# A change to a kernel

A Trainium2 kernel in raw Bass. Each change is traced through the code before it is run; then its result is given, and at the end why.

## The inputs

From the reference program:

~~~python
kernel_name = 'mk_adj_resnorm_d2_adj_r2_a765ba'
_drawn_inputs = setup_inputs
def setup_inputs(seed: int=0):
    np.random.seed(seed)
    _w = jnp.asarray
    def _rec_inputs():
        import jax
        import jax.numpy as jnp
        _gk = jax.random.key(seed)
        x = -0.0005207 + 1.001 * jax.random.normal(jax.random.fold_in(_gk, 1), (2048, 256), jnp.float32)
        _w = (1.0 + jnp.arange(2048, dtype=jnp.float32)) ** (-0.5)
        _w = _w / _w.mean()
        _pij = jnp.clip(0.00195312 * _w[:, None] * _w[None, :], 0.0, 1.0)
        _a = jax.random.uniform(jax.random.fold_in(_gk, 2), (2048, 2048)) < _pij
        adj = _a.astype(jnp.int32)
        return (x, adj)
    x, adj = _rec_inputs()
    def _L0_gnn_setup():
        import jax, jax.numpy as jnp
        import numpy as np
        HEAD_SIZE = 8
        QK_DIM = 256
        V_DIM = 256
        N = 2048
        ATT_DIM = QK_DIM // HEAD_SIZE
        SCALE = ATT_DIM ** (-0.5)
        NEG_FILL = jnp.float32(-9000000000000000.0)
        key = jax.random.key(seed)
        k1, k2, k3, k4 = jax.random.split(key, 4)
        x1 = jax.random.normal(k1, (N, QK_DIM), dtype=jnp.float32)
        x2 = jax.random.normal(k2, (N, QK_DIM), dtype=jnp.float32)
        v = jax.random.normal(k3, (N, V_DIM), dtype=jnp.float32)
        adj = jax.random.randint(k4, (N, N), 0, 2, dtype=jnp.int32)
        return {'x1': x1, 'x2': x2, 'v': v, 'adj': adj}
    _L0_gnn_all = _L0_gnn_setup()
    _L0_gnn_in = {k: v for k, v in _L0_gnn_all.items() if k in ('x2', 'v')}
    del _L0_gnn_all
    def _L1_gnn_setup():
        import jax, jax.numpy as jnp
        import numpy as np
        B, IN_F, OUT_F, H = (1024, 256, 256, 8)
        D = OUT_F // H
        key = jax.random.key(seed)
        ks = jax.random.split(key, 4)
        x = jax.random.normal(ks[0], (B, IN_F), dtype=jnp.float32)
        W_w = jax.random.normal(ks[1], (OUT_F, IN_F), dtype=jnp.float32) * (1.0 / np.sqrt(IN_F))
        W_b = jnp.zeros((OUT_F,), dtype=jnp.float32)
        a = jax.random.normal(ks[2], (2 * D, 1), dtype=jnp.float32) * 0.1
        adj = jax.random.randint(ks[3], (B, B), 0, 2, dtype=jnp.int32)
        return {'x': x, 'adj': adj, 'W_w': W_w, 'W_b': W_b, 'a': a}
    _L1_gnn_all = _L1_gnn_setup()
    _L1_gnn_in = {k: v for k, v in _L1_gnn_all.items() if k in ('W_w', 'W_b', 'a')}
    del _L1_gnn_all
    return {'x': x, 'adj': adj, 'L0_gnn_x2': _L0_gnn_in['x2'], 'L0_gnn_v': _L0_gnn_in['v'], 'L1_gnn_W_w': _L1_gnn_in['W_w'], 'L1_gnn_W_b': _L1_gnn_in['W_b'], 'L1_gnn_a': _L1_gnn_in['a']}
def setup_inputs(seed=0):
    import zlib
    import numpy as np
    out = dict(_drawn_inputs(seed))
    spreads = {'L1_gnn_W_b': (0.0, 0.1)}
    factors = {}
    for name, (base, spread) in spreads.items():
        noise = np.random.default_rng([zlib.crc32(name.encode()), seed]).standard_normal(out[name].shape)
        drawn = base * np.exp(spread * noise) if base else spread * noise
        out[name] = jnp.asarray(drawn.astype(out[name].dtype))
    for name, factor in factors.items():
        out[name] = (out[name] * factor).astype(out[name].dtype)
    return out
~~~

## The kernel

This version passes the check below. Parts that the changes do not touch are left out, as marked.

~~~python
from contextlib import ExitStack
import concourse.bass as bass
from concourse import mybir
F32 = mybir.dt.float32
BF16 = mybir.dt.bfloat16
I32 = mybir.dt.int32
I16 = mybir.dt.int16
ALU = mybir.AluOpType
ACT = mybir.ActivationFunctionType
AX_X = mybir.AxisListType.X
ts = bass.ts
P = 128
H = 8
SLOPE = 0.2
EPS = 1e-5
NEG0 = 9000000000000000.0
NEG1 = 1000000000.0
STEPS = (1 + 3 * H + 5, 1 + 5 * H + 8)
ELU_AT = 1 + 5 * H + 1
BIG = 2.0 ** 100
TINY = 1e-30
TOP = 8
RUN = 16
RING = (24, 44)
TURNED = 24
WEIGHTED = (3, 10)
PLACES_AHEAD = 64
CHUNKS = (16, 8, 6, 5, 5, 4, 4, 4, 4, 4, 3, 3, 3, 3, 3, 3)
SEGS = (16,) + (8,) * 2 + (4,) * 7 + (2,) * 6
BIG_TILE = 0
GROUPS = ((1,), (0,), (10, 11, 12, 13), (6, 7, 8, 9), (4, 5), (2, 3), (14, 15))
KEEP = (24, 0, 16, 16, 24, 24, 16)
BIG_GROUP = 1
REACH = (32, 128, 32, 32, 32, 32, 32)
RUN_ON = 10
AHEAD = 1.5
FORESIGHT = 0.1
V_FIRST = 15
LATER = {"rows": 2.0, "sign": 20.0, "norm": 0.5, ("gather", 0): 2.0, ("weigh", 0): -20.0, ("sums", 0): 2.0, ("turn", 0): 1.0, ("fill", 0): 5.0,
         "turn_pens": 0.5, "evac": 20.0, ("back", 1): 0.5, "elu": 1.0, "emit": 2.0}
class Steps:
    def __init__(self, eng, sem, base=0):
        self.eng, self.sem, self.base, self.n = eng, sem, base, 0
    def did(self, ins):
        ins.then_inc(self.sem, 1)
        self.n += 1
    def wait(self, but=0):
        if self.base + self.n - but > 0:
            self.eng.wait_ge(self.sem, self.base + self.n - but)
class Plan:
    def __init__(self):
        self.order = [t for g in GROUPS for t in g]
        self.k0, self.q0, self.C, self.c_first, self.first = [], [], [], {}, {}
        q = k = 0
        for g in GROUPS:
            self.k0.append(k)
            self.q0.append(q)
            c = 0
            for t in g:
                self.c_first[t], self.first[t] = c, q + c
                c += CHUNKS[t]
            self.C.append(c)
            q += c
            k += len(g)
        self.n_chunks = q
        self.batches, self.batch0, self.batch_of, self.reports = {}, {}, {}, []
        for layer in range(2):
            for g in range(len(GROUPS)):
                self.batch0[layer, g] = len(self.reports)
                ends = [self.c_first[t] + CHUNKS[t] for t in GROUPS[g]]
                pairs, c = [], 0
                while c < self.C[g]:
                    q = self.q0[g] + c
                    m = 2 if c + 1 < self.C[g] and q % RING[layer] != RING[layer] - 1 else 1
                    pairs.append((c, m))
                    for j in range(m):
                        self.batch_of[layer, q + j] = len(self.reports)
                    self.reports.append(layer == 0 or c % 8 == 6 or any(c < e <= c + m for e in ends))
                    c += m
                self.batches[layer, g] = pairs
        self.batch0[2, 0] = len(self.reports)
        self.pieces = {}
        i = 0
        for g in range(len(GROUPS)):
            self.pieces[g] = []
            for t in GROUPS[g]:
                for c in range(0, CHUNKS[t], 8):
                    self.pieces[g].append((self.order.index(t), i, c, min(8, CHUNKS[t] - c)))
                    i += 1
        self.n_pieces = i
        self.quads = {}
        for g in range(len(GROUPS)):
            quads, c = [], 0
            while c < self.C[g]:
                q = self.q0[g] + c
                m = min(4, self.C[g] - c, TURNED - q % TURNED)
                quads.append((q, m))
                c += m
            self.quads[g] = quads
        self.pens_at, at = [], 0
        for x in REACH:
            self.pens_at.append((at, at + P + 2 * x))
            at += 2 * P + 3 * x
        self.pens_width = at
        self.pen_turns = [[(0, 1)] if 2 * P + 3 * x <= 512 else [(0,), (1,)] for x in REACH]
    def reporting(self, b):
        return b + self.reports[b:].index(True)
    def reports_by(self, b):
        return sum(self.reports[:self.reporting(b) + 1])
    def weighed_into(self, b):
        n0 = self.batch0[1, 0]
        return b % WEIGHTED[0] if b < n0 else (b - n0) % WEIGHTED[1]
    def place_before(self, b):
        return max([i for i in range(b) if self.weighed_into(i) == self.weighed_into(b)], default=None)
    def behind(self, q):
        return sum(self.q0[g] + self.C[g] + RUN_ON <= q for g in range(len(GROUPS)))
    def pieces_by(self, g):
        return sum(len(self.pieces[i]) for i in range(g + 1))
    def group_of_k(self, k):
        return [g for g in range(len(GROUPS)) if self.k0[g] <= k][-1]
    def group_of_q(self, q):
        return [g for g in range(len(GROUPS)) if self.q0[g] <= q][-1]
    def tile_in_group(self, g, c):
        return [i for i, t in enumerate(GROUPS[g]) if self.c_first[t] <= c][-1]
    def found_by(self, q):
        g = self.group_of_q(q)
        if g == BIG_GROUP:
            return g + (q - self.q0[g]) // 4 + 1
        return g + 1 + (3 if g > BIG_GROUP else 0)
    def ended_in(self, layer, g, i):
        c0, m = self.batches[layer, g][i]
        return [self.k0[g] + j for j, t in enumerate(GROUPS[g]) if c0 < self.c_first[t] + CHUNKS[t] <= c0 + m]
class Order:
    def __init__(self):
        self.stages, self.last = {}, {}
    def put(self, engine, time, rank, stage, *after, lag=0.15, holds=None, frees=None):
        after = {a for a in after if a}
        rank += LATER.get(stage[:2], LATER.get(stage[0], 0.0))
        if stage[0] in self.last:
            after.add(self.last[stage[0]])
        self.last[stage[0]] = stage
        self.stages[stage] = (engine, time, rank, after, lag, holds, frees)
    def chains(self, followers):
        open_ends = {stage: len(followers.get(stage, [])) for stage in self.stages}
        done = [stage for stage, n in open_ends.items() if n == 0]
        chain = {}
        for stage in done:
            engine, time, _, after, lag, _, _ = self.stages[stage]
            chain[stage] = time + max((chain[f] + (0.0 if self.stages[f][0] == engine else lag) for f in followers.get(stage, [])), default=0.0)
            for a in after:
                open_ends[a] -= 1
                if open_ends[a] == 0:
                    done.append(a)
        return chain
    def flat(self):
        followers, missing, ready = {}, {}, {}
        for stage, (_, _, _, after, _, _, _) in self.stages.items():
# ... lines 158 to 165 left out
        for stage, n in missing.items():
# ... lines 167 to 169 left out
        def earliest(stage):
            holds = self.stages[stage][5]
            return max(ready[stage], free[holds]) if holds else ready[stage]
# ... lines 173 to 192 left out
def all_stages(plan):
    NG, NK, NQ = len(GROUPS), len(plan.order), plan.n_chunks
    o = Order()
    put = o.put
    parts_of = [4 if SEGS[t] > 4 else 2 for t in plan.order]
    where = [(layer, g, i) for layer in range(2) for g in range(NG) for i in range(len(plan.batches[layer, g]))]
    def last_rows(k):
        return ("rows", k, parts_of[k] - 1, parts_of[k])
    def piece(i):
        return [p for g in range(NG) for p in plan.pieces[g] if p[1] == i][0]
    def listed(q):
        g = plan.group_of_q(q)
        return ("find_big", (q - plan.q0[g]) // 4 * 4 + 3) if g == BIG_GROUP else ("find", g)
    def turned(layer, q):
        if layer:
            return ("choose", q)
        return [("copy_edges", a, m) for g in range(NG) for a, m in plan.quads[g] if a <= q < a + m][0]
    def last_pens(name, g):
        return (name, g, len(plan.pen_turns[g]) - 1)
    def scored(b):
        _, g, i = where[b]
        return ("score", 0, g, i // 2 * 2)
    def last_sums(layer, k):
        return ("sums",) + [w for w in where if w[0] == layer and k in plan.ended_in(*w)][0]
    def list_stages(g):
        n, k0, rank = len(GROUPS[g]), plan.k0[g], g - AHEAD
# ... lines 219 to 246 left out
                put("DVE", 0.62, rank, ("find_big", c), ("copy_big", c))
    def gather_stages(layer, g):
        for q in range(plan.q0[g], plan.q0[g] + plan.C[g]):
            after = [("weigh",) + where[plan.batch_of[layer, q - RING[layer]]]] if q >= RING[layer] else []
            if layer == 0:
                after += [listed(q), ("mean_v", 3) if q >= V_FIRST else None]
            else:
                after += [("store", NK - 1), ("weigh",) + where[len(where) // 2 - 1], ("back", 1, plan.behind(q) - 1) if plan.behind(q) else None]
            put("POOL", 1.25, 100 * layer + g, ("gather", layer, q), *after, lag=2.5)
    def edge_stages(layer, g):
        n, rank = layer * NG + g, 100 * layer + g
        early = rank - (1.3 if layer else 0.3)
        b0, nb = plan.batch0[layer, g], len(plan.batches[layer, g])
        last = ("weigh",) + where[b0 + nb - 1]
        if layer == 0:
            m, k0 = len(GROUPS[g]), plan.k0[g]
            put("POOL", 0.6 * m, rank - 0.5, ("left_1", g), ("x", g), ("queries", g - 2, len(plan.batches[0, g - 2]) - 1) if g >= 2 else None)
            put("POOL", 0.6 * m, rank - 0.5, ("left_2", g), ("left_1", g))
            for i, (c0, m) in enumerate(plan.batches[0, g]):
                put("PE", 0.36 * m, rank, ("queries", g, i), ("left_2", g), ("move", g), scored(b0 + i - 2) if b0 + i >= 2 else None)
            for i in range(0, nb, 2):
                some = plan.batches[0, g][i:i + 2]
                c = some[-1][0] + some[-1][1]
                put("DVE", 0.62 * sum(m for _, m in some) + 0.05, rank, ("score", 0, g, i), ("queries", g, i + len(some) - 1), ("gather", 0, plan.q0[g] + c - 1),
                    ("turn", 0, g - 2) if g >= 2 else None)
            scores = o.last["score"]
        else:
            put("DVE", 0.65, early, ("score", 1, g), ("add_src", g), ("gather", 1, (plan.q0[g] + plan.C[g] - 1) | 1), ("turn",) + divmod(n - 2, NG))
            scores = ("score", 1, g)
        for q, m in plan.quads[g] if layer == 0 else []:
            put("PE", 0.1 * m + 0.15, rank + 0.5, ("turn_edges", q, m), ("move", g), holds="pt")
            before = ("sums",) + where[plan.batch_of[0, q + m - 1 - TURNED]] if q + m > TURNED else None
            put("ACT", 0.13 * m + 0.1, rank + 0.5, ("copy_edges", q, m), ("turn_edges", q, m), before, frees="pt")
        one_before = bank_before(plan, n)
        put("PE", 0.7, early, ("turn", layer, g), scores, one_before and ("weigh",) + where[one_before - 1], listed(NQ - 1) if n == NG - 1 else None)
        put("DVE", 2.0 if g == BIG_GROUP else 1.4, early, ("scan", layer, g), ("turn", layer, g), last_pens("copy_pens", g), ("exp",) + divmod(n - 1, NG) if n else None)
        put("ACT", 0.35, early, ("exp", layer, g), ("scan", layer, g), ("back",) + divmod(n - 1, NG) if n else None)
        put("PE", 0.5, early, ("back", layer, g), ("exp", layer, g))
        for i, (c0, m) in enumerate(plan.batches[layer, g]):
            b = b0 + i
            had = plan.place_before(b)
            put("DVE", 0.34 * m, rank - 0.1, ("weigh", layer, g, i), ("back", layer, g), ("sums",) + where[plan.reporting(had)] if had is not None else None)
            firsts = [plan.k0[g] + j for j, t in enumerate(GROUPS[g]) if c0 <= plan.c_first[t] < c0 + m]
            for k in firsts:
                before = layer * NK + k - 2
                put("ACT", 0.3, rank - 0.5, ("diagonal", layer, k), ("filled", g), (("norm" if before < NK + 1 else "norm_a"), (before - 1) % NK) if before >= 1 else None)
                free = ("norm" if before < NK else "norm_a", before % NK) if before >= 0 else None
                put("PE", 0.6, rank - 0.2, ("fill", layer, k), ("diagonal", layer, k), ("copy_mean", layer), free)
            put("PE", 0.62 * m, rank - 0.1, ("sums", layer, g, i), ("weigh", layer, g, i), turned(layer, plan.q0[g] + c0 + m - 1), *[("fill", layer, k) for k in firsts])
    def tile_stages(layer, k, rank):
        end = last_sums(layer, k)
        if layer == 0:
            put("DVE", 1.2, rank - 0.2, ("norm", k), end, ("x", plan.group_of_k(k)), ("normed", k - 4) if k >= 4 else None)
            put("ACT", 1.0, rank - 0.3, ("spread_of", k), ("norm", k), ("project", k - 2) if k >= 2 else None)
            put("POOL", 1.1 if ends_layer(k) else 1.4, rank - 0.3, ("shift", k), ("spread_of", k))
            put("DVE" if ends_layer(k) else "ACT", 0.4 if ends_layer(k) else 0.65, rank - 0.3, ("normed", k), ("shift", k))
            bank = None if k == NK - 1 else "pt"
            put("PE", 0.75, rank - 0.2, ("turn_norm", k), ("normed", k), scored(len(plan.reports) // 2 - 1) if bank is None else None, holds=bank)
            put("ACT", 0.9, rank - 0.3, ("copy_norm", k), ("turn_norm", k), ("project", k - 2) if k >= 2 else None, frees=bank)
            put("PE", 1.7 if k < 8 else 2.25, rank - 0.2, ("project", k), ("copy_norm", k), None if bank is None else ("evac", k - 1) if k else ("copy_big", CHUNKS[BIG_TILE] - 1))
            put("ACT", 0.7, rank - 0.3, ("evac", k), ("project", k), ("store", k - 2) if k >= 2 else None)
            put("SP", 0.5, rank - 2, ("store", k), ("evac", k), lag=2.2)
            g = plan.group_of_k(k)
            if k == plan.k0[g] + len(GROUPS[g]) - 1:
                put("POOL", 0.7, rank - 0.3, ("spread", g), ("evac", k))
        else:
            put("DVE", 0.7, rank - 0.2, ("norm_a", k), end, ("emit", k - 4) if k >= 4 else ("normed", NK - 4 + k))
            put("ACT", 0.9, rank - 0.3, ("elu", k), ("norm_a", k), ("norm_b", k - 2) if k >= 2 else None)
            put("DVE", 1.05, rank - 0.2, ("norm_b", k), ("elu", k))
            put("ACT", 1.0, rank - 0.3, ("spread_of_b", k), ("norm_b", k))
            if k % 2:
                put("ACT", 0.5, rank - 0.3, ("guess", k // 2), ("spread_of_b", k))
                put("DVE", 0.8, rank - 0.3, ("refine", k // 2), ("guess", k // 2))
            put("ACT", 0.65, rank - 0.3, ("emit", k), ("refine", k // 2), ("out", k - 2) if k >= 2 else None)
            put("SP", 0.5, rank - 2, ("out", k), ("emit", k), lag=2.2)
# ... lines 322 to 354 left out
def ends_layer(k):
    return k >= len(CHUNKS) - len(GROUPS[-1])
def bank_of(n):
    return 1 if n >= len(GROUPS) - 1 and (n - len(GROUPS) + 1) % 2 == 0 else 0
def bank_before(plan, n):
    same = [i for i in range(n) if bank_of(i) == bank_of(n)]
    return plan.batch0[divmod(same[-1] + 1, len(GROUPS))] if same else 0
def general_pass(nc, block, x, xT, adj, kT, v, wT, w_b, a, out, sdT_dram, needed, out_stored, seen):
    N, C = x.shape
    D = C // H
    NT = N // P
    NB = N // 512
    SCALE = float(D) ** -0.5
    with ExitStack() as ctx:
        def sb(name, shape, dt=F32):
            return ctx.enter_context(nc.sbuf_tensor(name, shape, dt))
        def psum(name, shape):
            return ctx.enter_context(nc.psum_tensor(name, shape, F32))
        def sem(name):
            return ctx.enter_context(nc.semaphore(name))
# ... lines 375 to 382 left out
        fill = sb("fill", [P, N])
# ... lines 384 to 411 left out
        S = [{n: sem(f"{n}{layer}") for n in names} for layer in range(2)]
# ... lines 413 to 636 left out
def edge_pass(nc, block, x, adj, kv, w_nat, wT, w_b, a, out, table, needed, out_stored):
    seen = {}
    N, C = x.shape
    D = C // H
    NT = N // P
    D1 = D + 1
    CV = H * D1
    CG = CV + H
    CX = CG + H
    SCALE = float(D) ** -0.5
    plan = Plan()
    NG = len(GROUPS)
    MAXG = max(len(g) for g in GROUPS)
    MAXK = max(KEEP)
    M0 = TOP * SEGS[BIG_TILE] * 2
    with ExitStack() as ctx:
        def sb(name, shape, dt=F32):
            return ctx.enter_context(nc.sbuf_tensor(name, shape, dt))
        def psum(name, shape):
            return ctx.enter_context(nc.psum_tensor(name, shape, F32))
        def sem(name):
            return ctx.enter_context(nc.semaphore(name))
# ... lines 659 to 732 left out
        ring = sb("e_ring", [P, RING[0], C + CV])
# ... lines 734 to 742 left out
        weighted_0 = sb("e_weighted", [P, WEIGHTED[0], 2 * CV])
        left_flat = left[:].rearrange("p a b k c -> p (a b k c)")
        weighted = [weighted_0[:, i, :] for i in range(WEIGHTED[0])] + [left_flat[:, C + i * 2 * CV:C + (i + 1) * 2 * CV] for i in range(WEIGHTED[1] - WEIGHTED[0])]
        rden = sb("e_rden", [P, H])
        y = sb("e_y", [P, 4, C])
        below_zero = left[:, 0, 0, 0, :]
        elu = prod[:, 0, :].rearrange("p (i c) -> p i c", c=C)
# ... lines 750 to 769 left out
        softmax = [pc, pl]
        place_banks = [pl, pj]
        S = {}
        def s(name):
            if name not in S:
                S[name] = sem("e_" + name)
            return S[name]
# ... lines 777 to 783 left out
        for stage in stages:
# ... lines 785 to 787 left out
            elif stage[0] == "turn_src":
                turns_before[stage], src_turns_before[stage] = u, u_src
                u_src += 1
        def turn_bank_free(eng, stage):
            at_least(eng, "turns_copied", turns_before[stage])
            at_least(eng, "src_added", src_turns_before[stage])
        def edges_turned(q):
            return [turns_before[st] for st in turns_before if st[0] == "turn_edges" and st[1] <= q < st[1] + st[2]][0]
        def pens_turned(g):
            return turns_before["turn_pens", g, len(plan.pen_turns[g]) - 1]
        def sel(q):
            return sel_rows[:, q * P:(q + 1) * P]
        def landing(layer, q):
            return ring_loaded[q % RING[0] if layer == 0 else q % RING[1] // 2]
        def arrived(eng, layer, q):
            if layer == 0:
                eng.wait_ge(landing(0, q), 16 * (q // RING[0] + 1))
            else:
                before = len([i for i in range(plan.n_chunks) if i % RING[0] == q % RING[1] // 2])
                eng.wait_ge(landing(1, q), 16 * before + 32 * (q // RING[1] + 1))
        def at_least(eng, name, n):
            if n > 0:
                eng.wait_ge(s(name), n)
        def lens(g):
            return len(GROUPS[g]), plan.k0[g], plan.q0[g], plan.C[g]
        def pens_at(g, i):
            at = plan.pens_at[g][i]
            return at, at + P + (2 - i) * REACH[g]
        def width(g):
            return 3 if g == BIG_GROUP else KEEP[g] + 3
        def selection(layer, q, m):
            if layer and q < PLACES_AHEAD:
                return search[:, q:q + m, :]
            at = q - PLACES_AHEAD if layer else q % TURNED
            return sel_edges[:, at:at + m, :]
        def codes_in(ap):
            return ap.bitcast(I16).rearrange("p (n e) -> p n e", e=2)[:, :, 0]
        def upper(ap):
            return ap.bitcast(BF16).rearrange("p k (c e) -> p k c e", e=2)[:, :, :, 1]
        def norm_bank(k):
            return pq[1] if k == NT - 1 else pt
        def row_bank(k):
            return pq[0] if k == NT - 1 else pj
        def by_head(ap):
            return ap.rearrange("p (h d) -> p h d", d=D)
        @block.sync
        def _(sp):
            def load_adj(k):
                t = plan.order[k]
                if k >= 2:
                    sp.wait_ge(s("sgn_ready"), k - 1)
                sp.dma_start(adj_tile[:, k % 2, :], adj[t * P:(t + 1) * P, :]).then_inc(adj_loaded[k % 2], 16)
            def load_x(g):
                n, k0, _, _ = lens(g)
                t0 = GROUPS[g][0]
                sp.dma_start(xres[:, k0:k0 + n, :], x[t0 * P:(t0 + n) * P, :].rearrange("(t p) c -> p t c", p=P)).then_inc(x_loaded[g], 16)
# ... lines 844 to 880 left out
        def _(pool):
# ... lines 882 to 889 left out
            nc.gpsimd.affine_select(out=ident[:], in_=ident[:], compare_op=ALU.not_equal, fill=1.0, base=0,
                                    pattern=[[-1, P]], channel_multiplier=1).then_inc(s("const_ready"), 1)
            nc.gpsimd.iota(edge_at[:], pattern=[[P, 16]], base=0, channel_multiplier=1, allow_small_or_imprecise_dtypes=True).then_inc(s("const_ready"), 1)
            nc.gpsimd.iota(place_no[:], pattern=[[1, MAXK]], base=0, channel_multiplier=0, allow_small_or_imprecise_dtypes=True).then_inc(s("const_ready"), 1)
            nc.gpsimd.iota(row_no[:], pattern=[[1, P]], base=1, channel_multiplier=0, allow_small_or_imprecise_dtypes=True).then_inc(s("const_ready"), 1)
            nc.gpsimd.iota(sign_row[:, :, 1], pattern=[[0, NT]], base=1, channel_multiplier=1, allow_small_or_imprecise_dtypes=True).then_inc(s("const_ready"), 1)
            nc.gpsimd.iota(part_no[:], pattern=[[0, 1]], base=0, channel_multiplier=1, allow_small_or_imprecise_dtypes=True).then_inc(s("const_ready"), 1)
            for k, t in enumerate(plan.order):
                nc.gpsimd.memset(tile_base[:, k:k + 1], float(P * plan.c_first[t])).then_inc(s("const_ready"), 1)
# ... lines 899 to 904 left out
            nc.gpsimd.memset(a_diag[:], 0.0).then_inc(s("cleared"), 1)
            nc.gpsimd.memset(w_ext[:, :, 0:CV], 0.0).then_inc(s("cleared"), 1)
            nc.gpsimd.memset(b_row[:, 0:CV], 0.0).then_inc(s("cleared"), 1)
            pool.wait_ge(s("cleared"), 3)
            nc.gpsimd.memset(b_row[:, 0:CV].rearrange("p (h e) -> p h e", e=D1)[:, :, D:D1], 1.0).then_inc(s("cleared"), 1)
            nc.gpsimd.memset(eps[:], EPS).then_inc(s("const_ready"), 1)
            nc.gpsimd.memset(minus_half[:], -0.5).then_inc(s("const_ready"), 1)
            for k, t in enumerate(plan.order):
                nc.gpsimd.memset(caps[:, k:k + 1], float(P * CHUNKS[t]) + 0.75).then_inc(s("const_ready"), 1)
            for stage in stages:
                if stage[0] == "gather":
                    _, layer, q = stage
                    if q >= RING[layer]:
                        pool.wait_ge(s("weighted_ready"), plan.batch_of[layer, q - RING[layer]] + 1)
                    if layer == 0:
                        pool.wait_ge(s("found"), plan.found_by(q))
                        if q >= V_FIRST:
                            pool.wait_ge(s("mean_summed"), 1)
                    elif q == 0:
                        for i in range(2):
                            pool.wait_ge(table_stored[i], 16 * (NT // 2))
                        pool.wait_ge(s("weighted_ready"), plan.batch0[1, 0])
                    if layer and plan.behind(q) > plan.behind(q - 1):
                        pool.wait_ge(s("weight_turned"), NG + plan.behind(q))
                    nc.gpsimd.indirect_dma_start(out=rings[layer][:, q % RING[layer], :], out_offset=None, in_=kv if layer == 0 else table,
                                                 in_offset=bass.IndirectOffsetOnAxis(ap=col_i[:, q:q + 1], axis=0)).then_inc(landing(layer, q), 16)
                elif stage[0] == "left_1":
# ... lines 932 to 934 left out
                    if g >= 2:
                        pool.wait_ge(s("queries_moved"), plan.batch0[0, g - 1])
                    own.did(nc.gpsimd.tensor_tensor(left[:, g % 2, 0, 0:n, :], xres[:, k0:k0 + n, :], upper(xres[:, k0:k0 + n, :]), ALU.subtract))
                    own.wait()
# ... lines 939 to 968 left out
                elif stage[0] == "filled":
                    g = stage[1]
                    n, k0, _, _ = lens(g)
                    pool.wait_ge(s("sgn_ready"), k0 + n)
                    nc.gpsimd.tensor_scalar(filled[:, k0:k0 + n], signs[:, k0:k0 + n], 0.0, TINY, ALU.is_equal, ALU.max).then_inc(s("filled_ready"), 1)
                elif stage[0] == "flags":
                    g = stage[1]
# ... lines 976 to 986 left out
                elif stage[0] == "bad":
                    pool.wait_ge(s("mid_ready"), NG)
                    pool.wait_ge(s("kept_checked"), NG - 1)
                    pool.wait_ge(s("const_ready"), N_CONST)
                    own.wait()
# ... lines 992 to 998 left out
                    own.did(nc.gpsimd.tensor_scalar(bad[:, 2, :], found_n[:], 0.0, 0.0, ALU.is_equal, ALU.is_equal))
                    own.wait()
                    nc.gpsimd.tensor_scalar(bad[:, 1, :], end[:], 0.0, None, ALU.is_gt).then_inc(s("bad_ready"), 1)
                elif stage[0] == "spread":
                    g = stage[1]
                    n, k0, _, _ = lens(g)
                    pool.wait_ge(s("h_ready"), k0 + n)
                    some = [src_parts[:, i, k0:k0 + n, :] for i in range(3)]
                    own.did(nc.gpsimd.tensor_tensor(some[1], some[0], upper(some[0]), ALU.subtract))
                    own.wait()
                    nc.gpsimd.tensor_tensor(some[2], some[1], upper(some[1]), ALU.subtract).then_inc(s("src_parts_ready"), 1)
        @block.scalar
        def _(act):
            own = Steps(act, s("act_step"))
            nc.scalar.preload_act_table_set("natural_log_exp_and_others")
            for stage in stages:
# ... lines 1015 to 1019 left out
                elif stage[0] == "count":
# ... lines 1021 to 1024 left out
                    own.did(nc.scalar.activation(half[:, ks], signs[:, ks], ACT.Copy, bias=-0.25, scale=0.5))
                    nc.scalar.activation(middle[:, ks], signs[:, ks], ACT.Copy, bias=0.5, scale=0.5).then_inc(s("counted"), 1)
                elif stage[0] == "check":
                    g = stage[1]
                    n, k0, _, _ = lens(g)
                    K = KEEP[g]
# ... lines 1031 to 1052 left out
                elif stage[0] == "copy_pens":
                    g, i = stage[1:3]
                    CH = plan.C[g] * H
                    n = pens_at(g, plan.pen_turns[g][i][-1])[1] - pens_at(g, plan.pen_turns[g][i][0])[0]
                    at = pens_at(g, plan.pen_turns[g][i][0])[0]
                    act.wait_ge(s("edges_turned"), turns_before["turn_pens", g, i] + 1)
                    nc.scalar.copy(pens[0:CH, at:at + n], pt[0:CH, 0:n]).then_inc(s("turns_copied"), 1)
                elif stage[0] == "copy_edges":
                    _, q, m = stage
                    act.wait_ge(s("edges_turned"), turns_before["turn_edges", q, m] + 1)
                    if q + m > TURNED:
                        act.wait_ge(s("sums_done"), plan.reports_by(plan.batch_of[0, q + m - 1 - TURNED]))
                    nc.scalar.copy(selection(0, q, m).rearrange("p c r -> p (c r)"), pt[:, 0:m * P]).then_inc(s("turns_copied"), 1)
                elif stage[0] == "copy_w":
                    act.wait_ge(s("w_summed"), 1)
                    for k in range(2):
                        nc.scalar.copy(w_ext[:, k, CV:CX], pj[:, k * 2 * H:(k + 1) * 2 * H]).then_inc(s("w_ready"), 1)
                    nc.scalar.copy(b_row[:, CV:CX], pj[0:3, 4 * H:6 * H]).then_inc(s("w_ready"), 1)
                elif stage[0] == "copy_mean":
                    act.wait_ge(s("mean_summed"), stage[1] + 1)
                    at_least(act, "sums_read", stage[1] * NT)
                    nc.scalar.activation(mean_row[:], pj[:, 0:CV], ACT.Copy, scale=(1.0, 1.0 / N)[stage[1]]).then_inc(s("mean_ready"), 1)
                elif stage[0] == "exp":
                    _, layer, g = stage
                    n = layer * NG + g
                    CH = plan.C[g] * H
                    act.wait_ge(s("shifted_ready"), n + 1)
                    at_least(act, "weight_turned", n)
                    nc.scalar.activation(weight_t[0:CH, :], shifted[0:CH, :], ACT.Exp, scale=SCALE if layer == 0 else 1.0).then_inc(s("exp_ready"), 1)
                elif stage[0] == "spread_of":
                    k = stage[1]
                    one = slice(k % 4, k % 4 + 1)
                    act.wait_ge(s("z_ready"), k + 1)
# ... lines 1086 to 1100 left out
                elif stage[0] == "normed" and not ends_layer(stage[1]):
                    k = stage[1]
                    act.wait_ge(s("shift_ready"), k + 1)
                    nc.scalar.activation(xres[:, k, :], y[:, k % 4, :], ACT.Identity, bias=shift[:, k % 4:k % 4 + 1], scale=rstd[:, k % 4:k % 4 + 1]).then_inc(s("normed"), 1)
                elif stage[0] == "copy_norm":
                    k = stage[1]
# ... lines 1107 to 1110 left out
                    own.did(nc.scalar.activation(xts[k % 2][:, 0:P], norm_bank(k)[:, 0:P], ACT.Copy, accum_out=x_sums[:, 0, k:k + 1]))
                    nc.scalar.activation(xts[k % 2][:, P:C], norm_bank(k)[:, P:C], ACT.Copy, accum_out=x_sums[:, 1, k:k + 1]).then_inc(s("turns_copied"), 1)
                    own.wait()
                elif stage[0] == "evac":
# ... lines 1115 to 1144 left out
        def _(pe):
            for stage in stages:
# ... lines 1147 to 1155 left out
                elif stage[0] == "move":
                    g = stage[1]
                    n, k0, q0, C_g = lens(g)
                    W = width(g)
# ... lines 1160 to 1181 left out
                elif stage[0] == "turn_pens":
                    g, i = stage[1:3]
                    CH, X = plan.C[g] * H, REACH[g]
# ... lines 1185 to 1252 left out
                elif stage[0] == "turn":
                    _, layer, g = stage
                    n = layer * NG + g
                    CH = plan.C[g] * H
                    pe.wait_ge(s("scores_ready"), n + 1)
                    at_least(pe, "weighted_ready", bank_before(plan, n))
                    if n == NG - 1:
                        pe.wait_ge(s("list_read"), NG)
                    for j in range(3):
                        last = nc.tensor.transpose(softmax[bank_of(n)][0:CH, j * P:(j + 1) * P], score[:, n % 2, j:j + plan.C[g], :].rearrange("p c h -> p (c h)"), ident[:])
                    last.then_inc(s("scores_turned"), 1)
                elif stage[0] == "back":
                    _, layer, g = stage
                    n = layer * NG + g
                    CH = plan.C[g] * H
                    pe.wait_ge(s("exp_ready"), n + 1)
                    nc.tensor.transpose(softmax[bank_of(n)][:, 0:CH], weight_t[0:CH, :], ident[0:CH, 0:CH]).then_inc(s("weight_turned"), 1)
                elif stage[0] == "fill":
                    _, layer, k = stage
# ... lines 1272 to 1276 left out
                elif stage[0] == "sums":
# ... lines 1278 to 1281 left out
                    for j in range(m):
# ... lines 1283 to 1286 left out
                        t = plan.order[k]
                        final = c == plan.c_first[t] + CHUNKS[t] - 1
                        if j == 0:
                            pe.wait_ge(s("weighted_ready"), b + 1)
                        if layer == 0:
                            pe.wait_ge(s("turns_copied"), edges_turned(q) + 1)
                        else:
                            pe.wait_ge(s("chosen"), q + 1)
                        last = nc.tensor.matmul(po[n % 2][:, 0:CV], selection(layer, q, 1)[:, 0, :], weighted[plan.weighed_into(b)][:, j * CV:(j + 1) * CV], start=False, stop=final)
                    if plan.reports[b]:
                        last.then_inc(s("sums_done"), 1)
                elif stage[0] == "turn_norm":
                    k = stage[1]
                    pe.wait_ge(s("normed"), k + 1)
                    if k == NT - 1:
                        pe.wait_ge(s("queries_read"), plan.batch0[1, 0])
                    else:
                        turn_bank_free(pe, stage)
# ... lines 1305 to 1325 left out
        def _(dve):
            v = nc.vector
            st = Steps(dve, s("dve_step"))
            def with_x(k):
                return v.scalar_tensor_tensor(out=y[:, k % 4, :], in0=y[:, k % 4, :], scalar=1.0, in1=xres[:, k, :],
                                              op0=ALU.mult, op1=ALU.add, accum_out=total[:, k % 4:k % 4 + 1])
            def divide(n, k):
                t = plan.order[k]
                dve.wait_ge(s("sums_done"), plan.reports_by(plan.batch_of[n // NT, plan.first[t] + CHUNKS[t] - 1]))
                sums = po[n % 2][:, 0:CV].rearrange("p (h d) -> p h d", d=D1)
                st.did(v.reciprocal(rden[:], sums[:, :, D]))
                st.wait()
                v.tensor_tensor(by_head(y[:, k % 4, :]), sums[:, :, 0:D], rden[:].unsqueeze(2).to_broadcast([P, H, D]), ALU.mult).then_inc(s("sums_read"), 1)
                dve.wait_ge(s("sums_read"), n + 1)
# ... lines 1340 to 1342 left out
            for stage in stages:
# ... lines 1344 to 1408 left out
                elif stage[0] == "place":
                    g = stage[1]
                    n, k0, _, _ = lens(g)
                    K, W = width(g) - 3, width(g)
# ... lines 1413 to 1427 left out
                elif stage[0] == "pack":
                    g = stage[1]
                    n, k0, _, _ = lens(g)
                    K, W = width(g) - 3, width(g)
# ... lines 1432 to 1442 left out
                elif stage[0] == "find":
# ... lines 1444 to 1456 left out
                    else:
                        K, W = KEEP[g], width(g)
# ... lines 1459 to 1525 left out
                elif stage[0] == "scan":
                    _, layer, g = stage
                    n = layer * NG + g
                    CH, X = plan.C[g] * H, REACH[g]
# ... lines 1530 to 1541 left out
                    at_least(dve, "exp_ready", n)
                    v.tensor_tensor(shifted[0:CH, :], turned[0:CH, P:2 * P], run[0:CH, X:X + P], ALU.subtract).then_inc(s("shifted_ready"), 1)
                    dve.wait_ge(s("shifted_ready"), n + 1)
                elif stage[0] == "add_src":
# ... lines 1546 to 1549 left out
                elif stage[0] == "choose":
# ... lines 1551 to 1556 left out
                    elif q == PLACES_AHEAD:
                        dve.wait_ge(s("sums_done"), plan.batch0[1, 0])
                    v.tensor_scalar(selection(1, q, 1)[:, 0, :], row_no[:], row_of[:, q:q + 1], None, ALU.is_equal).then_inc(s("chosen"), 1)
                elif stage[0] == "weigh":
                    _, layer, g, i = stage
                    q0 = plan.q0[g]
                    n = layer * NG + g
# ... lines 1564 to 1566 left out
                    lo = C if layer == 0 else 0
                    dve.wait_ge(s("weight_turned"), n + 1)
                    had = plan.place_before(b)
                    if had is not None:
                        dve.wait_ge(s("sums_done"), plan.reports_by(had))
                    v.tensor_tensor(weighted[plan.weighed_into(b)][:, 0:m * CV].rearrange("p (c h d) -> p c h d", c=m, d=D1), rings[layer][:, at:at + m, lo:lo + CV].rearrange("p c (h d) -> p c h d", d=D1),
                                    softmax[bank_of(n)][:, c0 * H:(c0 + m) * H].rearrange("p (c h) -> p c h", h=H).unsqueeze(3).to_broadcast([P, m, H, D1]), ALU.mult).then_inc(s("weighted_ready"), 1)
                elif stage[0] == "norm":
                    k = stage[1]
# ... lines 1576 to 1624 left out
N_BELOW = 2
N_LIST = 26
N_CONST = 45
def resnorm_gnn(nc, x, xT, adj, kv, kT, v, w_nat, wT, w_b, a, out, table, sdT_dram):
    with nc.sbuf_tensor("needed", [1, 1], I32) as needed:
        with nc.semaphore("out_stored_even") as even, nc.semaphore("out_stored_odd") as odd:
            with nc.Block() as block:
                seen = edge_pass(nc, block, x, adj, kv, w_nat, wT, w_b, a, out, table, needed[:], [even, odd])
                general_pass(nc, block, x, xT, adj, kT, v, wT, w_b, a, out, sdT_dram, needed[:], [even, odd], seen)
def kernel(x, adj, L0_gnn_x2, L0_gnn_v, L1_gnn_W_w, L1_gnn_W_b, L1_gnn_a):
# ... lines 1635 to 1646 left out
    for name, arr in laid_out.items():
        arr = np.ascontiguousarray(arr)
        arrays[f"in_{name}"] = arr
        args.append(nc.dram_tensor(f"in_{name}", arr.shape, mybir.dt.from_np(arr.dtype), kind="ExternalInput").ap())
    N, C = x.shape
    args.append(nc.dram_tensor("out_0", x.shape, F32, kind="ExternalOutput").ap())
    args.append(nc.dram_tensor("table", (N, C + 2 * H), F32, kind="Internal").ap())
    args.append(nc.dram_tensor("sdT_dram", (H, N), F32, kind="Internal").ap())
# ... lines 1655 to 1657 left out
~~~

## The check

Each version is built for the chip and then run in the instruction-level simulator with its race detector on. The run must end, and the outputs must be finite and agree with the reference within bounds. A version can fail by a data race, a semaphore race, a deadlock, NaN or inf, wrong values, a read of memory that it has not written, or a refusal by the build. The simulator fills memory that was never written with NaN and refuses most reads of bytes that still belong to an earlier tile. The race detector takes semaphore waits and drains, with what follows from them, as order. Queue order serves between TensorE's matmuls and transposes, except in the row-tile case below; on another engine it does not order a compute instruction's write after an earlier compute instruction's read, whatever the distance. It also counts as data races, when nothing orders them, two engines on one PSUM bank and 32-partition quadrant, reads included; two matmuls from different row tiles of one tiling mode into one bank and quadrant; and two Pool instructions in which different Q7 cores both read or both write the same 16 partitions, the cores being counted from each operand's start partition. A wait on an engine's compute instruction covers its earlier compute instructions. Most reads of SBUF or PSUM bytes last written under another tensor's name are refused, padding included.

## Change 1, to the kernel above

~~~diff
--- before.py
+++ after.py
@@ -36,7 +36,7 @@
 AHEAD = 1.5
 FORESIGHT = 0.1
 V_FIRST = 15
-LATER = {"rows": 2.0, "sign": 20.0, "norm": 0.5, ("gather", 0): 2.0, ("weigh", 0): -20.0, ("sums", 0): 2.0, ("turn", 0): 1.0, ("fill", 0): 5.0,
+LATER = {"rows": 2.0, "sign": 20.0, "norm": 0.5, ("gather", 0): 2.0, ("weigh", 0): -20.0, "weigh_aside": -20.0, ("sums", 0): 2.0, ("turn", 0): 1.0, ("fill", 0): 5.0,
          "turn_pens": 0.5, "evac": 20.0, ("back", 1): 0.5, "elu": 1.0, "emit": 2.0}
 class Steps:
     def __init__(self, eng, sem, base=0):
@@ -79,6 +79,7 @@
                     c += m
                 self.batches[layer, g] = pairs
         self.batch0[2, 0] = len(self.reports)
+        self.where = [(layer, g, i) for layer in range(2) for g in range(len(GROUPS)) for i in range(len(self.batches[layer, g]))]
         self.pieces = {}
         i = 0
         for g in range(len(GROUPS)):
@@ -110,6 +111,11 @@
     def weighed_into(self, b):
         n0 = self.batch0[1, 0]
         return b % WEIGHTED[0] if b < n0 else (b - n0) % WEIGHTED[1]
+    def aside(self, b):
+        layer, g, i = self.where[b]
+        return layer == 0 and g < len(GROUPS) - 1 and i % 3 == 2
+    def weighed_by(self, b):
+        return sum(self.aside(i) == self.aside(b) for i in range(b + 1))
     def place_before(self, b):
         return max([i for i in range(b) if self.weighed_into(i) == self.weighed_into(b)], default=None)
     def behind(self, q):
@@ -200,6 +206,12 @@
         return ("rows", k, parts_of[k] - 1, parts_of[k])
     def piece(i):
         return [p for g in range(NG) for p in plan.pieces[g] if p[1] == i][0]
+    def weighed(b):
+        return ("weigh_aside" if plan.aside(b) else "weigh",) + where[b]
+    def all_weighed(b):
+        return [weighed(max(i for i in range(b) if plan.aside(i) == x)) for x in (False, True) if any(plan.aside(i) == x for i in range(b))]
+    def last_aside(g):
+        return weighed(max(i for i in range(plan.batch0[0, g + 1]) if plan.aside(i))) if g >= 0 else None
     def listed(q):
         g = plan.group_of_q(q)
         return ("find_big", (q - plan.q0[g]) // 4 * 4 + 3) if g == BIG_GROUP else ("find", g)
@@ -247,17 +259,16 @@
                 put("DVE", 0.62, rank, ("find_big", c), ("copy_big", c))
     def gather_stages(layer, g):
         for q in range(plan.q0[g], plan.q0[g] + plan.C[g]):
-            after = [("weigh",) + where[plan.batch_of[layer, q - RING[layer]]]] if q >= RING[layer] else []
+            after = [weighed(plan.batch_of[layer, q - RING[layer]])] if q >= RING[layer] else []
             if layer == 0:
                 after += [listed(q), ("mean_v", 3) if q >= V_FIRST else None]
             else:
-                after += [("store", NK - 1), ("weigh",) + where[len(where) // 2 - 1], ("back", 1, plan.behind(q) - 1) if plan.behind(q) else None]
+                after += [("store", NK - 1), *all_weighed(len(where) // 2), ("back", 1, plan.behind(q) - 1) if plan.behind(q) else None]
             put("POOL", 1.25, 100 * layer + g, ("gather", layer, q), *after, lag=2.5)
     def edge_stages(layer, g):
         n, rank = layer * NG + g, 100 * layer + g
         early = rank - (1.3 if layer else 0.3)
         b0, nb = plan.batch0[layer, g], len(plan.batches[layer, g])
-        last = ("weigh",) + where[b0 + nb - 1]
         if layer == 0:
             m, k0 = len(GROUPS[g]), plan.k0[g]
             put("POOL", 0.6 * m, rank - 0.5, ("left_1", g), ("x", g), ("queries", g - 2, len(plan.batches[0, g - 2]) - 1) if g >= 2 else None)
@@ -278,21 +289,26 @@
             before = ("sums",) + where[plan.batch_of[0, q + m - 1 - TURNED]] if q + m > TURNED else None
             put("ACT", 0.13 * m + 0.1, rank + 0.5, ("copy_edges", q, m), ("turn_edges", q, m), before, frees="pt")
         one_before = bank_before(plan, n)
-        put("PE", 0.7, early, ("turn", layer, g), scores, one_before and ("weigh",) + where[one_before - 1], listed(NQ - 1) if n == NG - 1 else None)
+        put("PE", 0.7, early, ("turn", layer, g), scores, *all_weighed(one_before), listed(NQ - 1) if n == NG - 1 else None)
         put("DVE", 2.0 if g == BIG_GROUP else 1.4, early, ("scan", layer, g), ("turn", layer, g), last_pens("copy_pens", g), ("exp",) + divmod(n - 1, NG) if n else None)
         put("ACT", 0.35, early, ("exp", layer, g), ("scan", layer, g), ("back",) + divmod(n - 1, NG) if n else None)
         put("PE", 0.5, early, ("back", layer, g), ("exp", layer, g))
         for i, (c0, m) in enumerate(plan.batches[layer, g]):
             b = b0 + i
             had = plan.place_before(b)
-            put("DVE", 0.34 * m, rank - 0.1, ("weigh", layer, g, i), ("back", layer, g), ("sums",) + where[plan.reporting(had)] if had is not None else None)
+            if layer == 0 and i == 0 and plan.aside(b0 + 2):
+                put("DVE", 0.25, rank - 25, ("copy_weights", g), ("back", 0, g), last_aside(g - 1))
+            if plan.aside(b):
+                put("POOL", 0.62 * m, rank - 0.1, ("weigh_aside", layer, g, i), ("copy_weights", g), ("sums",) + where[plan.reporting(had)] if had is not None else None)
+            else:
+                put("DVE", 0.34 * m, rank - 0.1, ("weigh", layer, g, i), ("back", layer, g), ("sums",) + where[plan.reporting(had)] if had is not None else None)
             firsts = [plan.k0[g] + j for j, t in enumerate(GROUPS[g]) if c0 <= plan.c_first[t] < c0 + m]
             for k in firsts:
                 before = layer * NK + k - 2
                 put("ACT", 0.3, rank - 0.5, ("diagonal", layer, k), ("filled", g), (("norm" if before < NK + 1 else "norm_a"), (before - 1) % NK) if before >= 1 else None)
                 free = ("norm" if before < NK else "norm_a", before % NK) if before >= 0 else None
                 put("PE", 0.6, rank - 0.2, ("fill", layer, k), ("diagonal", layer, k), ("copy_mean", layer), free)
-            put("PE", 0.62 * m, rank - 0.1, ("sums", layer, g, i), ("weigh", layer, g, i), turned(layer, plan.q0[g] + c0 + m - 1), *[("fill", layer, k) for k in firsts])
+            put("PE", 0.62 * m, rank - 0.1, ("sums", layer, g, i), weighed(b), turned(layer, plan.q0[g] + c0 + m - 1), *[("fill", layer, k) for k in firsts])
     def tile_stages(layer, k, rank):
         end = last_sums(layer, k)
         if layer == 0:
@@ -743,6 +759,7 @@
         weighted_0 = sb("e_weighted", [P, WEIGHTED[0], 2 * CV])
         left_flat = left[:].rearrange("p a b k c -> p (a b k c)")
         weighted = [weighted_0[:, i, :] for i in range(WEIGHTED[0])] + [left_flat[:, C + i * 2 * CV:C + (i + 1) * 2 * CV] for i in range(WEIGHTED[1] - WEIGHTED[0])]
+        weights_0 = sb("e_weights_0", [P, P])
         rden = sb("e_rden", [P, H])
         y = sb("e_y", [P, 4, C])
         below_zero = left[:, 0, 0, 0, :]
@@ -808,6 +825,13 @@
         def at_least(eng, name, n):
             if n > 0:
                 eng.wait_ge(s(name), n)
+        def weighed_all(eng, b):
+            for x in (False, True):
+                some = [i for i in range(b) if plan.aside(i) == x]
+                if some:
+                    weighed_one(eng, some[-1])
+        def weighed_one(eng, b):
+            eng.wait_ge(s("weighed_aside" if plan.aside(b) else "weighted_ready"), plan.weighed_by(b))
         def lens(g):
             return len(GROUPS[g]), plan.k0[g], plan.q0[g], plan.C[g]
         def pens_at(g, i):
@@ -915,7 +939,7 @@
                 if stage[0] == "gather":
                     _, layer, q = stage
                     if q >= RING[layer]:
-                        pool.wait_ge(s("weighted_ready"), plan.batch_of[layer, q - RING[layer]] + 1)
+                        weighed_one(pool, plan.batch_of[layer, q - RING[layer]])
                     if layer == 0:
                         pool.wait_ge(s("found"), plan.found_by(q))
                         if q >= V_FIRST:
@@ -923,7 +947,7 @@
                     elif q == 0:
                         for i in range(2):
                             pool.wait_ge(table_stored[i], 16 * (NT // 2))
-                        pool.wait_ge(s("weighted_ready"), plan.batch0[1, 0])
+                        weighed_all(pool, plan.batch0[1, 0])
                     if layer and plan.behind(q) > plan.behind(q - 1):
                         pool.wait_ge(s("weight_turned"), NG + plan.behind(q))
                     nc.gpsimd.indirect_dma_start(out=rings[layer][:, q % RING[layer], :], out_offset=None, in_=kv if layer == 0 else table,
@@ -999,6 +1023,19 @@
                     own.did(nc.gpsimd.tensor_scalar(bad[:, 2, :], found_n[:], 0.0, 0.0, ALU.is_equal, ALU.is_equal))
                     own.wait()
                     nc.gpsimd.tensor_scalar(bad[:, 1, :], end[:], 0.0, None, ALU.is_gt).then_inc(s("bad_ready"), 1)
+                elif stage[0] == "weigh_aside":
+                    _, _, g, i = stage
+                    b = plan.batch0[0, g] + i
+                    c0, m = plan.batches[0, g][i]
+                    at = (plan.q0[g] + c0) % RING[0]
+                    pool.wait_ge(s("weights_copied"), g + 1)
+                    for j in range(m):
+                        arrived(pool, 0, plan.q0[g] + c0 + j)
+                    had = plan.place_before(b)
+                    if had is not None:
+                        pool.wait_ge(s("sums_done"), plan.reports_by(had))
+                    nc.gpsimd.tensor_tensor(weighted[plan.weighed_into(b)][:, 0:m * CV].rearrange("p (c h d) -> p c h d", c=m, d=D1), ring[:, at:at + m, C:C + CV].rearrange("p c (h d) -> p c h d", d=D1),
+                                            weights_0[:, c0 * H:(c0 + m) * H].rearrange("p (c h) -> p c h", h=H).unsqueeze(3).to_broadcast([P, m, H, D1]), ALU.mult).then_inc(s("weighed_aside"), 1)
                 elif stage[0] == "spread":
                     g = stage[1]
                     n, k0, _, _ = lens(g)
@@ -1255,7 +1292,7 @@
                     n = layer * NG + g
                     CH = plan.C[g] * H
                     pe.wait_ge(s("scores_ready"), n + 1)
-                    at_least(pe, "weighted_ready", bank_before(plan, n))
+                    weighed_all(pe, bank_before(plan, n))
                     if n == NG - 1:
                         pe.wait_ge(s("list_read"), NG)
                     for j in range(3):
@@ -1287,7 +1324,7 @@
                         t = plan.order[k]
                         final = c == plan.c_first[t] + CHUNKS[t] - 1
                         if j == 0:
-                            pe.wait_ge(s("weighted_ready"), b + 1)
+                            weighed_one(pe, b)
                         if layer == 0:
                             pe.wait_ge(s("turns_copied"), edges_turned(q) + 1)
                         else:
@@ -1557,6 +1594,13 @@
                     elif q == PLACES_AHEAD:
                         dve.wait_ge(s("sums_done"), plan.batch0[1, 0])
                     v.tensor_scalar(selection(1, q, 1)[:, 0, :], row_no[:], row_of[:, q:q + 1], None, ALU.is_equal).then_inc(s("chosen"), 1)
+                elif stage[0] == "copy_weights":
+                    g = stage[1]
+                    CH = plan.C[g] * H
+                    dve.wait_ge(s("weight_turned"), g + 1)
+                    if g:
+                        weighed_one(dve, [b for b in range(plan.batch0[0, g]) if plan.aside(b)][-1])
+                    v.tensor_copy(weights_0[:, 0:CH], softmax[bank_of(g)][:, 0:CH]).then_inc(s("weights_copied"), 1)
                 elif stage[0] == "weigh":
                     _, layer, g, i = stage
                     q0 = plan.q0[g]
~~~

### Trace

1. The hunks, in order.
- `LATER`: rank offset for "weigh_aside".
- `Plan`: `where`, `aside(b)` (layer 0, g < 6, `i % 3 == 2`), `weighed_by(b)`.
- `all_stages`: `weighed`, `all_weighed`, `last_aside`; gather, turn and sums depend on them; unused `last` removed; new stages `copy_weights` (DVE) and `weigh_aside` (POOL).
- New SBUF `weights_0` [128,128] fp32.
- `weighed_all`, `weighed_one` on `weighted_ready` and `weighed_aside`.
- Pool: gather waits rewritten; new multiply reads `ring`, `weights_0`, writes `weighted`.
- PE: `turn` and `sums` waits rewritten.
- DVE: copy from `softmax[bank_of(g)]` to `weights_0`, increments `weights_copied`.

2. Numbers. C = 8, 16, 14, 16, 10, 11, 6; q0 = 0, 8, 24, 38, 54, 64, 75; 81 chunks. Layer 0, ring 24, a pair is cut where q % 24 = 23. g0: 4 batches. g1: 8 (last pair starts at q 22). g2: 7. g3: even starts, 8. g4: 5. g5: q 64, 66, 68, 70, 72, then 74 alone: 6. g6: 75, 77, 79: 3. batch0 = 0, 4, 12, 19, 27, 32, 38; batch0[1,0] = 41. Aside batches: 2; 6, 9; 14, 17; 21, 24; 29; 34, 37. Ten in all, each group 0..5 has one. For g6 `aside(40)` is false, so `copy_weights` exists for g = 0..5 and `weights_copied` reaching g+1 means the copy of group g.

3. Counts. `weighed_by` counts within one class, and each class is chained by name in `put` and runs on one engine. `weighed_one(pe, 2)`: `weighed_aside` >= 1. b = 3: `weighted_ready` >= 3 (batches 0, 1, 3). b = 40: 31. b = 41: 32. Totals match the increments. All four printed waits on `weighted_ready` are rewritten; omitted lines may hold others and are not guessed at.

4. Operands and space. The Trainium skill, "PSUM — Partial Sum Buffer", bars GpSimd from PSUM; the Pool multiply reads `ring` and `weights_0` and writes `weighted_0` (layer 0 uses slots b % 3), all SBUF, all from partition 0, so each Q7 core keeps its own partitions. CH is at most 16 × 8 = 128, inside `weights_0`. Growth is 512 bytes a partition; the total cannot be formed.

5. `weights_0`. Written by the copy after `weight_turned` >= g+1, columns 0:CH, before `pool.wait_ge(s("weights_copied"), g + 1)`. Batch 2 reads columns 32:48 of 64; batch 37 (c0 = 10, m = 1) reads 80:88 of 88. Overwrite for g = 1 follows `weighed_one(dve, 2)`, for g = 5 batch 29. Copy against earlier copy: copy g−1, then the aside of g−1, then copy g. Closed by those two waits.

6. `ring` and `weighted`. The aside waits `arrived(pool, 0, q)` for each chunk. Gather q = 28 overwrites slot 4, read by batch 2: `weighed_one(pool, 2)` covers that. Does it also cover the score stage's read of the slot? The aside follows the copy, `weight_turned`, exp, scan, turn, `scores_ready`; yes. Slot b % 3: batch 6 waits `sums_done` >= `reports_by(3)` = 4, and batch 9 waits on sums of 6, which followed `weighed_one(pe, 6)`. Ordered both ways.

7. PSUM reuse. `bank_of` is 0 for n = 0..5 and 1 for n = 6. `turn` of n+1 writes `pc`; must it follow the copy of group n? Turn 1: `weighed_all(pe, 4)` waits `weighted_ready` >= 3 and `weighed_aside` >= 1; the aside followed the copy, so the read is covered. Turn 7 (bank 0, `bank_before` = 38) waits batch 36 and aside 37. The copy and the weigh read the bank from the same engine, so no two-engine collision arises.

8. Counts that relied on engine order. `sums_done` increments in b order on PE, unchanged. `scores_ready` counts the score chain; layer-0 stages are named ("score", 0, g, i) and layer-1 ("score", 1, g), one chain, unchanged. Layer-1 gather 0 waits `weighted_ready` >= 31 and `weighed_aside` >= 10 before reusing ring memory. Layer-1 slots 0..2: `place_before(41)` = 39, via `sums_done`.

9. Can the stage graph or the queues form a cycle? Every engine walks `stages` in one order, so a hang needs a runtime wait that is missing from the `put` edges. Aside: `weights_copied` and `sums_done` are edges; `arrived` points at gathers that precede score, hence the copy. Copy: `("back", 0, g)` and `last_aside(g - 1)` = the largest aside below batch0[0,g], the same batch as the DVE line. Turn and gather edges mirror `weighed_all`/`weighed_one`; `all_weighed(0)` is empty. Ring cycle: the score of g1 needs gathers up to q 23, none gated. g2 needs q up to 37, gated on chunks up to 13 (batch 6, aside), which needs group 1's back. g3 needs q 53, gated on chunk 29 (batch 14). g6 needs q 80, gated on chunk 56 (batch 28). No group spans more than 16 chunks, below 24, so all gates point to earlier groups.

10. Names in the graph. `weighed` for layer 1 gives ("weigh", 1, g, i), which exists. `plan.aside(b0 + 2)` stays in range. `LATER.get(stage[:2], ...)` takes tuples, unaffected. `("sums",) + where[plan.reporting(had)]` is an earlier batch in layer 0. The order of calls to `edge_stages` and the rest of `flat` are left out.

11. Neighbours. On Pool the new multiply shares no buffer with `left_1`, `filled`, `spread`; it does not touch `own`, so step counts stay. An aside increments `weighed_aside`, then a later gather on the same queue waits on it. Two asides: 6 writes slot 0, 9 writes slot 0, ordered through sums of 6 (step 6). On DVE the copy uses its own semaphore, not `st`. One side effect: the last batch of g5 (37) is now on Pool; among the printed waits that meant "group finished weighing" are turn 7 and layer-1 gather 0, both handled. The new ranks reorder stages, and `turns_before` is recomputed from `stages`; whether omitted code leans on a particular order cannot be seen.

12. Values. The copy is fp32 to fp32, indexed by the same c0 × H as the DVE weigh, with `at` and the columns C:C+CV equal to `lo = C`. The product is the same fp32 multiply.

13. Weighing. No printed line yields a fault. The riskiest new access is the DVE read of `pc` in `copy_weights` against the next turn's write, closed by `weighed_all(pe, bank_before(plan, n))` through `weighed_aside` and `weights_copied`. Remaining risks lie in unseen lines: SBUF headroom for 512 bytes, an unconverted wait on `weighted_ready`, an ordering exposed by the reshuffle. The forecast is a pass.

Verdict before the run: it passes the check (chance of passing: 72 in 100).

### Result

The version passed the check.

## Why change 1 passed

A near version failed with a data race:

~~~text
PsumBankConflict: PSUM bank conflict (core 0): DVE READ(e_pc) and the earlier Activation READ(e_pc) both use PSUM bank 7, partitions 0-31, and nothing orders them: the earlier instruction is Activation instruction #35 and engine DVE is only synchronized with Activation instructions through #31.
Prior Instruction I-1332 : ACT Activation wait:S[e_weight_turned]>=1 out=[dt.float32@e_weights_0_set:[[128, 128], [1, 64]]] in=[dt.float32@e_pc_set:[[512, 128], [1, 64]], 0, 1, 0] func=ActivationFunctionType.Copy  update:S[e_weights_copied]++1
[cut]
~~~

From that version to this one:

~~~diff
--- before.py
+++ after.py
@@ -297,6 +297,6 @@
             b = b0 + i
             had = plan.place_before(b)
-            if layer == 0 and i == 2 and plan.aside(b):
-                put("ACT", 0.35, rank - 0.15, ("copy_weights", g), ("back", 0, g), last_aside(g - 1))
+            if layer == 0 and i == 0 and plan.aside(b0 + 2):
+                put("DVE", 0.25, rank - 25, ("copy_weights", g), ("back", 0, g), last_aside(g - 1))
             if plan.aside(b):
                 put("POOL", 0.62 * m, rank - 0.1, ("weigh_aside", layer, g, i), ("copy_weights", g), ("sums",) + where[plan.reporting(had)] if had is not None else None)
@@ -1117,11 +1117,4 @@
                     at_least(act, "weight_turned", n)
                     nc.scalar.activation(weight_t[0:CH, :], shifted[0:CH, :], ACT.Exp, scale=SCALE if layer == 0 else 1.0).then_inc(s("exp_ready"), 1)
-                elif stage[0] == "copy_weights":
-                    g = stage[1]
-                    CH = plan.C[g] * H
-                    act.wait_ge(s("weight_turned"), g + 1)
-                    if g:
-                        weighed_one(act, [b for b in range(plan.batch0[0, g]) if plan.aside(b)][-1])
-                    nc.scalar.activation(weights_0[:, 0:CH], softmax[bank_of(g)][:, 0:CH], ACT.Copy, scale=1.0).then_inc(s("weights_copied"), 1)
                 elif stage[0] == "spread_of":
                     k = stage[1]
@@ -1602,4 +1595,11 @@
                         dve.wait_ge(s("sums_done"), plan.batch0[1, 0])
                     v.tensor_scalar(selection(1, q, 1)[:, 0, :], row_no[:], row_of[:, q:q + 1], None, ALU.is_equal).then_inc(s("chosen"), 1)
+                elif stage[0] == "copy_weights":
+                    g = stage[1]
+                    CH = plan.C[g] * H
+                    dve.wait_ge(s("weight_turned"), g + 1)
+                    if g:
+                        weighed_one(dve, [b for b in range(plan.batch0[0, g]) if plan.aside(b)][-1])
+                    v.tensor_copy(weights_0[:, 0:CH], softmax[bank_of(g)][:, 0:CH]).then_inc(s("weights_copied"), 1)
                 elif stage[0] == "weigh":
                     _, layer, g, i = stage
~~~

The easiest place to break is the new read of `softmax[bank_of(g)]` in `copy_weights`. It and the `weigh` multiply of the same group both start after `weight_turned` reaches g+1, and for group 0 no printed wait joins them. The rule comes from the Trainium skill, "PSUM — Partial Sum Buffer", and the check agrees with it: two engines must not touch one bank and quadrant unordered, and reads against reads count. The change holds because `v.tensor_copy(weights_0[:, 0:CH], softmax[bank_of(g)][:, 0:CH])` runs on DVE, the engine of `weigh`, so both readers are one engine.

The near version made the same copy with `nc.scalar.activation`, with the same two waits. Its message names that copy, I-1332: it waits on `e_weight_turned` >= 1 and moves 64 columns, which is group 0 (8 chunks × 8 heads). The DVE side is cut off. It is likely a `weigh` of group 0, whose printed waits are `weight_turned` and `sums_done`, never `weights_copied`. Before the change no such copy existed.

The next write of the bank is also ordered. `weighed_all(pe, bank_before(plan, n))` waits on `weighed_aside`, and that multiply followed `pool.wait_ge(s("weights_copied"), g + 1)`. A chip run is not run.

The trace in hindsight. Step 7 decided it. Step 2 is false: "C = 8, 16, 14, 16, 10, 11, 6" is 8, 16, 12, 16, 9, 11, 6; q0 = 0, 8, 24, 36, 52, 61, 72; 78 chunks; batch0 = 0, 4, 12, 18, 26, 31, 37; batch0[1,0] = 40; aside batches 2, 6, 9, 14, 17, 20, 23, 28, 33, 36; the batch of g6 with i = 2 is 39, not 40. Carried errors: step 5 "Batch 37" is 36, "batch 29" is 28; step 7 "`bank_before` = 38" is 37, and "waits batch 36 and aside 37" is 35 and 36; step 8 ">= 31" is 30, "`place_before(41)` = 39" is 37; step 9 "up to 37", "q 53", "q 80" are 35, 51, 77, so its gating chunks 13, 29, 56 are 11, 27, 53, in batches 5 (not an aside), 13 and 26; step 11 "(37)" is 36. The orderings survive the recount. The result settles step 13's doubts over left-out lines: space, unconverted waits, reordering.

To carry over. When a change adds a reader of a PSUM bank, as here to stage data in SBUF for GpSimd, list every engine that reads or writes that bank and quadrant in the same window. The new read must be on the engine of the existing readers or be joined to them by a semaphore, since two reads collide too.
